# A change to a kernel

A Trainium2 kernel in raw Bass. Each change is traced through the code before it is run; then its result is given, and at the end why.

## The inputs

The reference program's inputs, by name, type and shape:

~~~text
dense_ctx: float32 [2048, 16]
ids: int32 [2048, 27]
tbl_0: float32 [1250, 128]
tbl_1: float32 [1250, 128]
tbl_2: float32 [125000, 128]
tbl_3: float32 [1250, 128]
tbl_4: float32 [1000, 128]
tbl_5: float32 [1000, 128]
tbl_6: float32 [12500, 128]
tbl_7: float32 [1250, 128]
tbl_8: float32 [1000, 128]
tbl_9: float32 [12500, 128]
tbl_10: float32 [1000, 128]
tbl_11: float32 [1000, 128]
tbl_12: float32 [12500, 128]
tbl_13: float32 [1250, 128]
tbl_14: float32 [1250, 128]
tbl_15: float32 [1250, 128]
tbl_16: float32 [12500, 128]
tbl_17: float32 [1000, 128]
tbl_18: float32 [12500, 128]
tbl_19: float32 [12500, 128]
tbl_20: float32 [1000, 128]
tbl_21: float32 [12500, 128]
tbl_22: float32 [1250, 128]
tbl_23: float32 [1000, 128]
tbl_24: float32 [1000, 128]
tbl_25: float32 [1000, 128]
tbl_26: float32 [12500, 128]
W_top1: float32 [367, 512]
b_top1: float32 [512]
W_top2: float32 [512, 256]
b_top2: float32 [256]
W_top3: float32 [256, 1]
~~~

## The kernel

This version passes the check below.

~~~python
import concourse.bass as bass
from concourse import mybir
from contextlib import ExitStack
import numpy as np
P = 128
FEATURES = 27
DIM = 128
DENSE = 16
MACRO = 2 * P
N_ONE_HOT = 11
GATHER_ALL = (1, 3, 5, 7)
GROUP = 4
PIECE = 32
def feature_order(table_rows):
    one_hot = sorted(range(len(table_rows)), key=lambda f: (table_rows[f], f))[:N_ONE_HOT]
    return [f for f in range(len(table_rows)) if f not in one_hot], one_hot
def row_groups(t):
    ng = FEATURES - N_ONE_HOT
    return [(f, GROUP) for f in range(0, ng, GROUP)] + [(FEATURES - 1, 1)] * (t // 2 in GATHER_ALL)
def pair_blocks():
    return [(1, 0, 8, 0, 8, 8), (1, 0, 16, 0, 8, 16), (1, 0, 24, 0, 2, 24), (3, 8, 4, 0, 4, 4), (6, 4, 2, 0, 2, 2),
            (13, 2, 1, 0, 1, 1), (26, 1, 0, 0, 1, 1)]
def pair_rows(order):
    rows = []
    for count, step, r0, c0, height, width in pair_blocks():
        for b in range(count):
            for r in range(height):
                for c in range(width):
                    j, i = order[b * step + r0 + r + 1], order[b * step + c0 + c]
                    rows.append(max(i, j) * (max(i, j) - 1) // 2 + min(i, j))
    assert sorted(rows) == list(range(FEATURES * (FEATURES - 1) // 2))
    return rows
def build(nc, dense_t, index_t, ids_t, tables, w1, b1, w2, b2, w3, out):
    f32, f32r, i32 = mybir.dt.float32, mybir.dt.float32r, mybir.dt.int32
    ALU, ACT = mybir.AluOpType, mybir.ActivationFunctionType
    gathered, one_hot = feature_order([t.shape[0] for t in tables])
    NG, NO = len(gathered), len(one_hot)
    order = gathered + one_hot
    MACROS = ids_t.shape[0]
    LAST = MACROS - 1
    TILES = 2 * MACROS
    ROWS_P = 125
    CHUNKS = [tables[f].shape[0] // ROWS_P for f in one_hot]
    WIDTHS = sorted(set(CHUNKS))
    HID1, HID2 = w2.shape
    NJ = FEATURES - 1
    BLOCK = 32
    QUADS = P // 4
    BANK = 512
    QB = QUADS // 2
    PAIRS = FEATURES * NJ // 2
    KC = 3
    K_PAIRS = PAIRS - 2 * P
    K_LAST = K_PAIRS + DENSE + 1
    N1, N2 = HID1 // P, HID2 // P
    TG = NG // GROUP
    RING = 7
    SLOTS = 3
    HOTS = 4
    BANKS = 4
    GROUPS = [(k, 2) for k in range(0, NO - 1, 2)] + [(NO - 1, 1)]
    NGR = len(GROUPS)
    UNITS = [CHUNKS[k] // 2 for k, n in GROUPS]
    PIECES = [2 * n * MACRO // PIECE for k, n in GROUPS]
    assert NG == TG * GROUP and all(CHUNKS[k] == CHUNKS[k + n - 1] for k, n in GROUPS)
    assert all(tables[f].shape[0] == ROWS_P * c for f, c in zip(one_hot, CHUNKS)) and N2 == 2
    EARLY = NGR - 1
    looks = [(m, g) for m in range(MACROS) for g in range(NGR) if g < EARLY or m not in GATHER_ALL]
    look_no = {x: i for i, x in enumerate(looks)}
    first_unit, units = {}, 0
    for m, g in looks:
        first_unit[m, g] = units
        units += UNITS[g]
    turns = [(t, g) for t in range(TILES) for g in range(len(row_groups(t)))]
    turn_no = {x: i for i, x in enumerate(turns)}
    index_at, rows_due, columns, counts = [], [], 0, [0] * RING
    for i, (t, g) in enumerate(turns):
        index_at.append(columns)
        columns += row_groups(t)[g][1]
        counts[i % RING] += 16 * row_groups(t)[g][1]
        rows_due.append(counts[i % RING])
    bank_uses = [("look", 0, g) for g in range(EARLY)]
    for m in range(MACROS):
        for h in range(2):
            bank_uses += [("turn", 2 * m + h, g) for g in range(len(row_groups(2 * m + h)))]
            after = [(m, 4)] * (m > 0) + [(m, 5), (m + 1, 0), (m + 1, 1)] if h == 0 else [(m + 1, 2), (m + 1, 3)]
            bank_uses += [("look", *x) for x in after if x in look_no]
    use_of = {u: i for i, u in enumerate(bank_uses)}
    ctx = ExitStack()
    with ctx:
        def sb(name, shape, dt=f32):
            return ctx.enter_context(nc.sbuf_tensor(name, shape, dt))
        def sem(name):
            return ctx.enter_context(nc.semaphore(name))
        ident = sb("ident", [P, P])
        shifts = {w: sb(f"shifts{w}", [P, 2]) for w in WIDTHS}
        table_hi = [sb(f"table_hi{k}", [P, CHUNKS[k], DIM], f32r) for k in range(NO)]
        table_lo = [sb(f"table_lo{k}", [P, CHUNKS[k], DIM], f32r) for k in range(NO)]
        index = sb("index", [P, columns], i32)
        rows = [sb(f"rows{r}", [P, GROUP * DIM]) for r in range(RING)]
        id_rows = [sb(f"id_rows{s}", [P, 2 * MACRO], i32) for s in range(2)]
        shifted = [sb(f"shifted{s}", [P, max(PIECES) + 1, PIECE + 2]) for s in range(2)]
        hot = [sb(f"hot{s}", [P, (max(PIECES) + 1) * PIECE], f32r) for s in range(HOTS)]
        emb = [sb(f"emb{s}", [P, QUADS, 4, FEATURES]) for s in range(SLOTS)]
        byj = sb("byj", [P, 2, NJ, BLOCK])
        feats = sb("feats", [P, 2, PAIRS])
        feats_t = sb("feats_t", [P, KC, MACRO])
        w1_sb = sb("w1_sb", [P, KC, HID1])
        w2_sb = sb("w2_sb", [P, N1, HID2])
        b2_sb = sb("b2_sb", [P, N2])
        w3_sb = sb("w3_sb", [P, N2])
        h1 = sb("h1", [P, N1, MACRO])
        h2 = sb("h2", [P, N2, MACRO])
        ones = sb("ones", [P, 1])
        weighed_h2 = sb("weighed_h2", [P, MACRO])
        y_row = sb("y_row", [1, MACRO])
        places = [emb[2][:, :, :, :].rearrange("p q s f -> p (q s f)")[:, i * 1024:(i + 1) * 1024] for i in range(3)]
        places += [byj[:, :, :, :].rearrange("p h j i -> p (h j i)"), h1[:, :, :].rearrange("p n b -> p (n b)"),
                   w1_sb[:, :, :].rearrange("p c n -> p (c n)"), w2_sb[:, :, :].rearrange("p c n -> p (c n)")]
        PLACE = [0, 1, 2, 3, 4, 5, 6, 0, 4, 6, 5]
        coming = [places[PLACE[k]][0:ROWS_P, 0:CHUNKS[k] * DIM].rearrange("p (c d) -> p c d", c=CHUNKS[k])
                  for k in range(NO)]
        look = [ctx.enter_context(nc.psum_tensor(f"look{i}", [P, BANK], f32)) for i in range(BANKS)]
        prod = ctx.enter_context(nc.psum_tensor("prod", [P, 2, BANK], f32))
        mlp = [ctx.enter_context(nc.psum_tensor(f"mlp{i}", [P, BANK], f32)) for i in range(2)]
        tail_banks = [[mlp[1], mlp[0], mlp[0], mlp[1]], [look[0], look[1], look[2], look[3]]]
        zeroed = sem("zeroed")
        consts_made = sem("consts_made")
        pads_set = sem("pads_set")
        weights_in = sem("weights_in")
        table_in = [sem(f"table_in{k}") for k in range(NO)]
        hi_made = sem("hi_made")
        lo_made = sem("lo_made")
        index_in = sem("index_in")
        rows_in = [sem(f"rows_in{r}") for r in range(RING)]
        ids_in = [sem(f"ids_in{s}") for s in range(2)]
        ids_shifted = sem("ids_shifted")
        hot_made = sem("hot_made")
        hot_used = sem("hot_used")
        turned_rows = sem("turned_rows")
        look_read = sem("look_read")
        prod_full = sem("prod_full")
        blocks_turned = sem("blocks_turned")
        pairs_packed = sem("pairs_packed")
        dense_in = sem("dense_in")
        turned_full, turned_read = sem("turned_full"), sem("turned_read")
        l1_full, l1_read = sem("l1_full"), sem("l1_read")
        l2_full, l2_read = sem("l2_full"), sem("l2_read")
        h2_half_weighed = sem("h2_half_weighed")
        h2_weighed = sem("h2_weighed")
        l3_full, l3_read = sem("l3_full"), sem("l3_read")
        y_out = sem("y_out")
        N_WEIGHTS = KC + 4
        N_CONSTS = len(WIDTHS) + 3
        block = ctx.enter_context(nc.Block())
        @block.sync
        def _(sp):
            def load_table(k):
                if PLACE[k] in PLACE[:k]:
                    sp.wait_ge(lo_made, PLACE.index(PLACE[k]) + 1)
                rows_of = tables[one_hot[k]].rearrange("(p c) d -> p c d", c=CHUNKS[k])
                for lo, hi in ((0, 112), (112, ROWS_P)):
                    sp.dma_start(coming[k][lo:hi, :, :], rows_of[lo:hi, :, :]).then_inc(table_in[k], 16)
            def load_ids(m, g):
                if (m, g) not in look_no:
                    return
                k, n = GROUPS[g]
                use = look_no[m, g]
                if use >= 2:
                    sp.wait_ge(ids_shifted, use - 1)
                sp.dma_start(id_rows[use % 2][:, 0:n * MACRO].rearrange("p (f b) -> p f b", f=n),
                             ids_t[m:m + 1, k:k + n, :].broadcast_to([P, n, MACRO])).then_inc(ids_in[use % 2], 16)
            def load_weights():
                for c in range(KC):
                    n = P if c < KC - 1 else K_LAST - 1
                    sp.dma_start(w1_sb[0:n, c, :], w1[c * P:c * P + n, :]).then_inc(weights_in, 16)
                sp.dma_start(w1_sb[K_LAST - 1:K_LAST, KC - 1, :], b1).then_inc(weights_in, 16)
                sp.dma_start(w2_sb[:, :, :], w2.rearrange("(c p) n -> p c n", p=P)).then_inc(weights_in, 16)
                sp.dma_start(b2_sb[:, :], b2).then_inc(weights_in, 16)
                sp.dma_start(w3_sb[:, :], w3).then_inc(weights_in, 16)
            def store_y(u):
                sp.wait_ge(l3_read, u + 1)
                sp.dma_start(out[u * MACRO:(u + 1) * MACRO, :].rearrange("b o -> o b"),
                             y_row[0:1, :]).then_inc(y_out, 16)
            def store_last_y(h):
                sp.wait_ge(l3_read, LAST + h + 1)
                at = LAST * MACRO + h * P
                sp.dma_start(out[at:at + P, :].rearrange("b o -> o b"),
                             y_row[0:1, h * P:(h + 1) * P]).then_inc(y_out, 16)
            for g in range(EARLY):
                load_ids(0, g)
                load_table(2 * g)
                load_table(2 * g + 1)
            load_table(NO - 1)
            load_ids(0, EARLY)
            for g in range(NGR):
                load_ids(1, g)
            sp.wait_ge(lo_made, NO)
            load_weights()
            for m in range(2, MACROS):
                load_ids(m, 0)
                for g in range(1, NGR):
                    load_ids(m, g)
                if m >= 3:
                    store_y(m - 3)
            store_y(LAST - 2)
            store_y(LAST - 1)
            store_last_y(0)
            store_last_y(1)
            sp.wait_ge(y_out, 16 * (MACROS + 1))
        @block.gpsimd
        def _(pool):
            nc.gpsimd.memset(ident[:, :], 0.0).then_inc(zeroed, 1)
            for w in WIDTHS:
                nc.gpsimd.iota(shifts[w][:, :], pattern=[[-(w // 2), 2]], base=0, channel_multiplier=-w,
                               allow_small_or_imprecise_dtypes=True).then_inc(consts_made, 1)
            for s in range(2):
                nc.gpsimd.memset(shifted[s][:, max(PIECES), :], 0.0).then_inc(consts_made, 1)
            pool.wait_ge(zeroed, 1)
            nc.gpsimd.affine_select(out=ident[:, :], in_=ident[:, :], compare_op=ALU.not_equal, fill=1.0,
                                    base=0, pattern=[[-1, P]], channel_multiplier=1).then_inc(consts_made, 1)
            pool.wait_ge(index_in, 16)
            for use, (t, g) in enumerate(turns):
                r = use % RING
                if use >= RING:
                    pool.wait_ge(turned_rows, use - RING + 1)
                first, n = row_groups(t)[g]
                for i in range(n):
                    at = index_at[use] + i
                    nc.gpsimd.indirect_dma_start(
                        out=rows[r][:, i * DIM:(i + 1) * DIM], out_offset=None, in_=tables[order[first + i]],
                        in_offset=bass.IndirectOffsetOnAxis(ap=index[:, at:at + 1], axis=0),
                    ).then_inc(rows_in[r], 16)
        @block.tensor
        def _(pe):
            pe.wait_ge(consts_made, N_CONSTS)
            pe.wait_ge(pads_set, 3)
            def open_bank(use):
                i = use_of[use]
                if i >= BANKS:
                    pe.wait_ge(look_read, i - BANKS + 1)
                return look[i % BANKS]
            def turn_rows(t, first=0, last=None):
                for g in range(first, len(row_groups(t)) if last is None else last):
                    use = turn_no[t, g]
                    bank = open_bank(("turn", t, g))
                    pe.wait_ge(rows_in[use % RING], rows_due[use])
                    for i in range(row_groups(t)[g][1]):
                        done = nc.tensor.transpose(bank[:, i * P:(i + 1) * P], rows[use % RING][:, i * DIM:(i + 1) * DIM],
                                                   ident[:, :])
                    done.then_inc(turned_rows, 1)
            def look_up(m, g, t=None, quads=()):
                k, n = GROUPS[g]
                bank = open_bank(("look", m, g))
                if m == 0:
                    pe.wait_ge(lo_made, k + n)
                for u in range(UNITS[g]):
                    x = first_unit[m, g] + u
                    pe.wait_ge(hot_made, x + 1)
                    for part in range(2):
                        c = part * UNITS[g] + u
                        for i in range(n):
                            at = (part * n + i) * MACRO
                            seen = hot[x % HOTS][0:ROWS_P, at:at + MACRO]
                            half = bank[:, i * MACRO:(i + 1) * MACRO]
                            nc.tensor.matmul(half, table_hi[k + i][0:ROWS_P, c, :], seen,
                                             start=(c == 0 and i == 0), stop=False, skip_group_check=True)
                            last = nc.tensor.matmul(half, table_lo[k + i][0:ROWS_P, c, :], seen,
                                                    start=False, stop=(c == CHUNKS[k] - 1), skip_group_check=True)
                    last.then_inc(hot_used, 1)
                    if quads and quads[u + 1] > quads[u]:
                        products(t, quads[u], quads[u + 1])
            def products(t, lo, hi):
                if lo == 0:
                    read = use_of["turn", t, len(row_groups(t)) - 1]
                    for g in (4, 5):
                        read = max(read, use_of.get(("look", t // 2, g), 0))
                    pe.wait_ge(look_read, read + 1)
                    if t > 0:
                        pe.wait_ge(blocks_turned, t)
                e = emb[t % SLOTS]
                for q in range(lo, hi):
                    bank = prod[:, q // QB, 0:NJ * QB].rearrange("p (j q) -> p j q", q=QB)
                    for s in range(4):
                        last = nc.tensor.matmul(bank[BLOCK * s:BLOCK * s + NJ, :, q % QB],
                                                e[:, q, s, 0:NJ], e[:, q, s, 1:FEATURES],
                                                start=True, stop=True, tile_position=(0, BLOCK * s))
                if hi == QUADS:
                    last.then_inc(prod_full, 1)
            def turn_chunk(c, h, bank, at):
                n = P if c < KC - 1 else K_PAIRS
                return nc.tensor.transpose(bank[0:n, at:at + P], feats[:, h, c * P:c * P + n], ident[:, :])
            def layer1_units(bank, at, n, lo, hi):
                for c in range(KC):
                    k = P if c < KC - 1 else K_LAST
                    done = nc.tensor.matmul(bank[:, at:at + hi - lo], w1_sb[0:k, c, n * P:(n + 1) * P],
                                            feats_t[0:k, c, lo:hi], start=(c == 0), stop=(c == KC - 1))
                return done
            def layer2_units(bank, at, n, lo, hi):
                for c in range(N1):
                    done = nc.tensor.matmul(bank[:, at:at + hi - lo], w2_sb[:, c, n * P:(n + 1) * P],
                                            h1[:, c, lo:hi], start=(c == 0), stop=(c == N1 - 1))
                return done
            def turn_feats(u):
                pe.wait_ge(pairs_packed, u + 1)
                if u > 0:
                    pe.wait_ge(l2_read, u)
                for c in (0, 1):
                    for h in range(2):
                        last = turn_chunk(c, h, mlp[0], c * MACRO + h * P)
                last.then_inc(turned_full, 1)
                if u > 0:
                    pe.wait_ge(l3_read, u)
                for h in range(2):
                    last = turn_chunk(2, h, mlp[1], h * P)
                last.then_inc(turned_full, 1)
            def layer1(u, t=None):
                pe.wait_ge(turned_read, u * 2 + 2)
                pe.wait_ge(dense_in, u * 16 + 16)
                if u == 0:
                    pe.wait_ge(weights_in, 16 * N_WEIGHTS)
                for n in range(N1):
                    last = layer1_units(mlp[n // 2], (n % 2) * MACRO, n, 0, MACRO)
                    if n % 2 == 1:
                        last.then_inc(l1_full, 1)
                    if t is not None:
                        products(t, n * QUADS // N1, (n + 1) * QUADS // N1)
            def layer2(u):
                pe.wait_ge(l1_read, u * 2 + 2)
                for n in range(N2):
                    last = layer2_units(mlp[0], n * MACRO, n, 0, MACRO)
                last.then_inc(l2_full, 1)
            def layer3(u):
                pe.wait_ge(h2_weighed, u + 1)
                nc.tensor.matmul(mlp[1][0:1, 0:MACRO], ones[:, :], weighed_h2[:, :],
                                 start=True, stop=True).then_inc(l3_full, 1)
            def turn_tail(h):
                pe.wait_ge(pairs_packed, LAST + h + 1)
                for c in range(KC):
                    last = turn_chunk(c, h, tail_banks[h][0], c * P)
                last.then_inc(turned_full, 1)
            def layer1_tail(h, t=None):
                pe.wait_ge(turned_read, LAST * 2 + h + 1)
                if h == 0:
                    pe.wait_ge(dense_in, LAST * 16 + 16)
                    pe.wait_ge(l2_read, LAST)
                for n in range(N1):
                    last = layer1_units(tail_banks[h][1], n * P, n, h * P, (h + 1) * P)
                    if n == N1 - 1:
                        last.then_inc(l1_full, 1)
                    if t is not None:
                        products(t, n * QUADS // N1, (n + 1) * QUADS // N1)
            def layer2_tail(h):
                pe.wait_ge(l1_read, LAST * 2 + h + 1)
                for n in range(N2):
                    last = layer2_units(tail_banks[h][2], n * P, n, h * P, (h + 1) * P)
                last.then_inc(l2_full, 1)
            def layer3_tail(h):
                pe.wait_ge(l2_read, LAST + h + 1)
                if h == 0:
                    pe.wait_ge(l3_read, LAST)
                for c in range(N2):
                    last = nc.tensor.matmul(tail_banks[h][3][0:1, 0:P], w3_sb[:, c:c + 1], h2[:, c, h * P:(h + 1) * P],
                                            start=(c == 0), stop=(c == N2 - 1))
                last.then_inc(l3_full, 1)
            FIRST_QUADS = (0, 0, 8, 8, 16)
            THEN_QUADS = (16, 16, 24, 24, 32)
            def macro(m):
                turn_rows(2 * m)
                if m > 0:
                    look_up(m, 4)
                if (m, 5) in look_no:
                    look_up(m, 5)
                if m > 1:
                    layer3(m - 2)
                if m < LAST:
                    look_up(m + 1, 0, 2 * m, FIRST_QUADS)
                if m > 0:
                    turn_feats(m - 1)
                if m < LAST:
                    look_up(m + 1, 1, 2 * m, THEN_QUADS)
                if m > 0:
                    layer1(m - 1, 2 * m if m == LAST else None)
                turn_rows(2 * m + 1, 0, None if m < LAST else TG - 1)
                if m > 0:
                    layer2(m - 1)
                if m < LAST:
                    look_up(m + 1, 2, 2 * m + 1, FIRST_QUADS)
                    look_up(m + 1, 3, 2 * m + 1, THEN_QUADS)
            for g in range(EARLY):
                look_up(0, g)
            for m in range(MACROS):
                macro(m)
            turn_rows(TILES - 1, TG - 1)
            turn_tail(0)
            layer1_tail(0, TILES - 1)
            layer3(LAST - 1)
            layer2_tail(0)
            turn_tail(1)
            layer1_tail(1)
            layer3_tail(0)
            layer2_tail(1)
            layer3_tail(1)
        @block.scalar
        def _(act):
            def load_dense(u):
                if u > 0:
                    act.wait_ge(l1_full, u * 2)
                act.dma_start(feats_t[K_PAIRS:K_PAIRS + DENSE, KC - 1, :],
                              dense_t[:, u * MACRO:(u + 1) * MACRO]).then_inc(dense_in, 16)
            def round_table(k):
                act.wait_ge(table_in[k], 32)
                nc.scalar.copy(table_hi[k][0:ROWS_P, :, :], coming[k]).then_inc(hi_made, 1)
            def copy_turned(t, first=0, last=None):
                for g in range(first, len(row_groups(t)) if last is None else last):
                    f, n = row_groups(t)[g]
                    act.wait_ge(turned_rows, turn_no[t, g] + 1)
                    nc.scalar.copy(emb[t % SLOTS][:, :, :, f:f + n].rearrange("p q s f -> p s q f"),
                                   look[use_of["turn", t, g] % BANKS][:, 0:n * P].rearrange("p (f s q) -> p s q f", s=4, q=QUADS)
                                   ).then_inc(look_read, 1)
            def shift_ids(m, g):
                k, n = GROUPS[g]
                if (m, g) not in look_no:
                    return
                use = look_no[m, g]
                act.wait_ge(ids_in[use % 2], 16 * (use // 2 + 1))
                if use >= 2:
                    before = looks[use - 2]
                    act.wait_ge(hot_made, first_unit[before] + UNITS[before[1]])
                ids = id_rows[use % 2][0:ROWS_P, 0:n * MACRO].rearrange("p (a b) -> p a b", b=PIECE)
                for part in range(2):
                    lo, hi = part * PIECES[g] // 2, (part + 1) * PIECES[g] // 2
                    done = nc.scalar.activation(shifted[use % 2][0:ROWS_P, lo:hi, 0:PIECE], ids, ACT.Identity,
                                                bias=shifts[CHUNKS[k]][0:ROWS_P, part:part + 1])
                done.then_inc(ids_shifted, 1)
            def copy_looked_up(m, g):
                k, n = GROUPS[g]
                act.wait_ge(hot_used, first_unit[m, g] + UNITS[g])
                bank = look[use_of["look", m, g] % BANKS][:, 0:n * MACRO].rearrange("p (f b) -> p f b", f=n)
                for h in range(2):
                    done = nc.scalar.copy(
                        emb[(2 * m + h) % SLOTS][:, :, :, NG + k:NG + k + n].rearrange("p q s f -> p s q f"),
                        bank[:, :, h * P:(h + 1) * P].rearrange("p f (s q) -> p s q f", s=4))
                done.then_inc(look_read, 1)
            def relu1(u):
                for i in range(2):
                    act.wait_ge(l1_full, u * 2 + i + 1)
                    nc.scalar.activation(h1[:, 2 * i:2 * i + 2, :].rearrange("p n b -> p (n b)"),
                                         mlp[i][:, :], ACT.Relu).then_inc(l1_read, 1)
            def relu2(u):
                act.wait_ge(l2_full, u + 1)
                if u > 0:
                    act.wait_ge(h2_weighed, u)
                else:
                    act.wait_ge(weights_in, 16 * N_WEIGHTS)
                for n in range(N2):
                    done = nc.scalar.activation(h2[:, n, :], mlp[0][:, n * MACRO:(n + 1) * MACRO], ACT.Relu,
                                                bias=b2_sb[:, n:n + 1])
                done.then_inc(l2_read, 1)
            def relu1_tail(h):
                act.wait_ge(l1_full, LAST * 2 + h + 1)
                nc.scalar.activation(h1[:, :, h * P:(h + 1) * P],
                                     tail_banks[h][1][:, :].rearrange("p (n b) -> p n b", n=N1),
                                     ACT.Relu).then_inc(l1_read, 1)
            def relu2_tail(h):
                act.wait_ge(h2_weighed, LAST)
                act.wait_ge(l2_full, LAST + h + 1)
                for n in range(N2):
                    done = nc.scalar.activation(h2[:, n, h * P:(h + 1) * P], tail_banks[h][2][:, n * P:(n + 1) * P],
                                                ACT.Relu, bias=b2_sb[:, n:n + 1])
                done.then_inc(l2_read, 1)
            def macro(m):
                copy_turned(2 * m, 0, 3)
                if m > 0:
                    shift_ids(m + 1, 0)
                copy_turned(2 * m, 3)
                if m == 0:
                    round_table(NO - 1)
                else:
                    copy_looked_up(m, 4)
                shift_ids(m + 1, 1)
                if (m, 5) in look_no:
                    copy_looked_up(m, 5)
                if m < LAST:
                    shift_ids(m + 1, 2)
                    shift_ids(m + 1, 3)
                    act.wait_ge(prod_full, 2 * m + 1)
                    copy_looked_up(m + 1, 0)
                    copy_looked_up(m + 1, 1)
                if m > 0:
                    relu1(m - 1)
                    load_dense(m)
                copy_turned(2 * m + 1, 0, None if m < LAST else TG - 1)
                if m > 0:
                    relu2(m - 1)
                if m < LAST:
                    shift_ids(m + 1, 4)
                    copy_looked_up(m + 1, 2)
                    shift_ids(m + 1, 5)
                    copy_looked_up(m + 1, 3)
            act.dma_start(index[:, :], index_t).then_inc(index_in, 16)
            act.wait_ge(pads_set, 3)
            act.wait_ge(consts_made, N_CONSTS)
            load_dense(0)
            shift_ids(0, 0)
            round_table(0)
            round_table(1)
            shift_ids(0, 1)
            round_table(2)
            round_table(3)
            shift_ids(0, 2)
            round_table(4)
            round_table(5)
            copy_looked_up(0, 0)
            shift_ids(0, 3)
            round_table(6)
            round_table(7)
            copy_looked_up(0, 1)
            shift_ids(0, 4)
            round_table(8)
            round_table(9)
            copy_looked_up(0, 2)
            shift_ids(0, 5)
            copy_looked_up(0, 3)
            shift_ids(1, 0)
            copy_looked_up(0, 4)
            for m in range(MACROS):
                macro(m)
            copy_turned(TILES - 1, TG - 1)
            relu1_tail(0)
            relu2_tail(0)
            relu1_tail(1)
            relu2_tail(1)
        @block.vector
        def _(dve):
            nc.vector.memset(prod[:, :, :], 0.0).then_inc(pads_set, 1)
            nc.vector.memset(feats_t[96:P, KC - 1, :], 1.0).then_inc(pads_set, 1)
            nc.vector.memset(ones[:, :], 1.0).then_inc(pads_set, 1)
            dve.wait_ge(consts_made, N_CONSTS)
            def make_rest(k):
                dve.wait_ge(hi_made, k + 1)
                nc.vector.tensor_tensor(table_lo[k][0:ROWS_P, :, :], coming[k],
                                        table_hi[k][0:ROWS_P, :, :].bitcast(f32), ALU.subtract).then_inc(lo_made, 1)
            def make_hot(m, g, first=0, last=None):
                use = look_no[m, g]
                if first == 0:
                    dve.wait_ge(ids_shifted, use + 1)
                pieces = PIECES[g] + (1 if m > 0 else 0)
                for u in range(first, UNITS[g] if last is None else last):
                    x = first_unit[m, g] + u
                    if x >= HOTS:
                        dve.wait_ge(hot_used, x - HOTS + 1)
                    nc.vector.tensor_scalar(hot[x % HOTS][0:ROWS_P, 0:pieces * PIECE].rearrange("p (a b) -> p a b", b=PIECE),
                                            shifted[use % 2][0:ROWS_P, 0:pieces, 0:PIECE],
                                            float(u), None, ALU.is_equal).then_inc(hot_made, 1)
            def copy_feats_t(u):
                dve.wait_ge(turned_full, u * 2 + 1)
                nc.vector.tensor_copy(feats_t[:, 0:2, :].rearrange("p c b -> p (c b)"), mlp[0][:, :]).then_inc(turned_read, 1)
                dve.wait_ge(turned_full, u * 2 + 2)
                nc.vector.tensor_copy(feats_t[0:K_PAIRS, 2, :], mlp[1][0:K_PAIRS, 0:MACRO]).then_inc(turned_read, 1)
            def copy_tail(h):
                dve.wait_ge(turned_full, LAST * 2 + h + 1)
                bank = tail_banks[h][0]
                nc.vector.tensor_copy(feats_t[:, 0:2, h * P:(h + 1) * P],
                                      bank[:, 0:2 * P].rearrange("p (c b) -> p c b", c=2))
                nc.vector.tensor_copy(feats_t[0:K_PAIRS, 2, h * P:(h + 1) * P],
                                      bank[0:K_PAIRS, 2 * P:3 * P]).then_inc(turned_read, 1)
            def turn_blocks(t):
                dve.wait_ge(prod_full, t + 1)
                if t >= 2:
                    dve.wait_ge(pairs_packed, t // 2)
                nc.vector.transpose(byj[:, t % 2, :, :],
                                    prod[:, :, 0:NJ * QB].rearrange("p b (j q) -> p j b q", q=QB)
                                    ).then_inc(blocks_turned, 1)
            def pack_pairs(m, lo, hi):
                dve.wait_ge(blocks_turned, 2 * m + hi)
                if m > 0:
                    dve.wait_ge(turned_full, 2 * m)
                cells = byj[:, lo:hi, :, :].rearrange("p h j i -> p h (j i)")
                to = 0
                for count, step, r0, c0, height, width in pair_blocks():
                    at, size = r0 * BLOCK + c0, count * height * width
                    if count == 1:
                        part = byj[:, lo:hi, r0:r0 + height, c0:c0 + width]
                        packed = feats[:, lo:hi, to:to + size].rearrange("p h (r c) -> p h r c", r=height)
                    elif height == 1:
                        part = cells[:, :, at:NJ * BLOCK:step * (BLOCK + 1)]
                        packed = feats[:, lo:hi, to:to + size]
                    else:
                        span = step * (BLOCK + 1)
                        part = cells[:, :, 0:count * span].rearrange("p h (b x) -> p h b x", x=span)
                        part = part[:, :, :, r0 * BLOCK:(r0 + height) * BLOCK]
                        part = part.rearrange("p h b (r i) -> p h b r i", i=BLOCK)[:, :, :, :, c0:c0 + width]
                        packed = feats[:, lo:hi, to:to + size].rearrange("p h (b r c) -> p h b r c", b=count, r=height)
                    done = nc.vector.tensor_copy(packed, part)
                    to += size
                done.then_inc(pairs_packed, 1)
            def weigh_h2(u):
                dve.wait_ge(l2_read, u + 1)
                if u > 0:
                    dve.wait_ge(l3_full, u)
                nc.vector.tensor_scalar(weighed_h2[:, :], h2[:, 0, :], w3_sb[:, 0:1], None, ALU.mult
                                        ).then_inc(h2_half_weighed, 1)
                dve.wait_ge(h2_half_weighed, u + 1)
                nc.vector.scalar_tensor_tensor(weighed_h2[:, :], h2[:, 1, :], w3_sb[:, 1:2], weighed_h2[:, :],
                                               ALU.mult, ALU.add).then_inc(h2_weighed, 1)
            def copy_y(u):
                dve.wait_ge(l3_full, u + 1)
                if u > 0:
                    dve.wait_ge(y_out, u * 16)
                nc.vector.tensor_copy(y_row[0:1, :], mlp[1][0:1, 0:MACRO]).then_inc(l3_read, 1)
            def copy_tail_y(h):
                dve.wait_ge(l3_full, LAST + h + 1)
                if h == 0:
                    dve.wait_ge(y_out, LAST * 16)
                nc.vector.tensor_copy(y_row[0:1, h * P:(h + 1) * P], tail_banks[h][3][0:1, 0:P]).then_inc(l3_read, 1)
            def macro(m):
                if m > 0:
                    make_hot(m, 4, 3)
                else:
                    make_rest(NO - 1)
                if (m, 5) in look_no:
                    make_hot(m, 5)
                if m < LAST:
                    make_hot(m + 1, 0)
                if m > 1:
                    copy_y(m - 2)
                if m > 0:
                    pack_pairs(m - 1, 0, 2)
                if m == LAST:
                    return
                make_hot(m + 1, 1)
                if m > 0:
                    copy_feats_t(m - 1)
                make_hot(m + 1, 2, 0, 3)
                turn_blocks(2 * m)
                make_hot(m + 1, 2, 3)
                make_hot(m + 1, 3, 0, 3)
                if m > 0:
                    weigh_h2(m - 1)
                make_hot(m + 1, 3, 3)
                make_hot(m + 1, 4, 0, 3)
                turn_blocks(2 * m + 1)
            for g in range(EARLY):
                make_hot(0, g, 0, 2)
                make_rest(2 * g)
                make_rest(2 * g + 1)
                make_hot(0, g, 2)
            for m in range(MACROS):
                macro(m)
            copy_feats_t(LAST - 1)
            turn_blocks(TILES - 2)
            pack_pairs(LAST, 0, 1)
            copy_tail(0)
            weigh_h2(LAST - 1)
            turn_blocks(TILES - 1)
            pack_pairs(LAST, 1, 2)
            copy_y(LAST - 1)
            copy_tail(1)
            copy_tail_y(0)
            copy_tail_y(1)
def kernel(**inputs):
    import concourse.bacc as bacc
    from concourse.bass_utils import run_bass_kernel_spmd
    nc = bacc.Bacc("TRN2", target_bir_lowering=False, num_devices=1)
    arrays = {}
    def give(name, array):
        array = np.ascontiguousarray(array)
        arrays[f"in_{name}"] = array
        return nc.dram_tensor(f"in_{name}", array.shape, mybir.dt.from_np(array.dtype), kind="ExternalInput").ap()
    tables = [np.asarray(inputs[f"tbl_{f}"]) for f in range(FEATURES)]
    gathered, one_hot = feature_order([t.shape[0] for t in tables])
    w1 = np.asarray(inputs["W_top1"])
    pairs = FEATURES * (FEATURES - 1) // 2
    rows = pair_rows(gathered + one_hot) + list(range(pairs, w1.shape[0]))
    ids = np.asarray(inputs["ids"])
    out = nc.dram_tensor("out_0", (ids.shape[0], 1), mybir.dt.float32, kind="ExternalOutput").ap()
    ids_t = ids[:, one_hot].reshape(-1, MACRO, len(one_hot)).transpose(0, 2, 1)
    order = gathered + one_hot
    index_t = np.stack([ids[t * P:(t + 1) * P, order[f + i]] for t in range(len(ids) // P)
                        for f, n in row_groups(t) for i in range(n)], axis=1)
    build(nc, give("dense_t", np.asarray(inputs["dense_ctx"]).T), give("index_t", index_t), give("ids_t", ids_t),
          [give(f"tbl_{f}", t) for f, t in enumerate(tables)],
          give("w1", w1[rows]), give("b1", np.asarray(inputs["b_top1"]).reshape(1, -1)),
          give("w2", inputs["W_top2"]), give("b2", np.asarray(inputs["b_top2"]).reshape(-1, P).T),
          give("w3", np.asarray(inputs["W_top3"]).reshape(-1, P).T), out)
    return run_bass_kernel_spmd(nc, [arrays], core_ids=[0]).results[0]["out_0"]
~~~

## The check

Each version is built for the chip and then run in the instruction-level simulator with its race detector on. The run must end, and the outputs must be finite and agree with the reference within bounds. A version can fail by a data race, a semaphore race, a deadlock, NaN or inf, wrong values, a read of memory that it has not written, or a refusal by the build. The simulator fills memory that was never written with NaN and refuses most reads of bytes that still belong to an earlier tile.

## Change 1, to the kernel above

~~~diff
--- before.py
+++ after.py
@@ -64,8 +64,8 @@
     PIECES = [2 * n * MACRO // PIECE for k, n in GROUPS]
     assert NG == TG * GROUP and all(CHUNKS[k] == CHUNKS[k + n - 1] for k, n in GROUPS)
     assert all(tables[f].shape[0] == ROWS_P * c for f, c in zip(one_hot, CHUNKS)) and N2 == 2
-    EARLY = NGR - 1
-    looks = [(m, g) for m in range(MACROS) for g in range(NGR) if g < EARLY or m not in GATHER_ALL]
+    EARLY = 4
+    looks = [(m, g) for m in range(MACROS) for g in range(NGR) if g < NGR - 1 or m not in GATHER_ALL]
     look_no = {x: i for i, x in enumerate(looks)}
     first_unit, units = {}, 0
     for m, g in looks:
@@ -83,7 +83,7 @@
     for m in range(MACROS):
         for h in range(2):
             bank_uses += [("turn", 2 * m + h, g) for g in range(len(row_groups(2 * m + h)))]
-            after = [(m, 4)] * (m > 0) + [(m, 5), (m + 1, 0), (m + 1, 1)] if h == 0 else [(m + 1, 2), (m + 1, 3)]
+            after = [(m, 4), (m, 5), (m + 1, 0), (m + 1, 1)] if h == 0 else [(m + 1, 2), (m + 1, 3)]
             bank_uses += [("look", *x) for x in after if x in look_no]
     use_of = {u: i for i, u in enumerate(bank_uses)}
     ctx = ExitStack()
@@ -114,12 +114,14 @@
         ones = sb("ones", [P, 1])
         weighed_h2 = sb("weighed_h2", [P, MACRO])
         y_row = sb("y_row", [1, MACRO])
-        places = [emb[2][:, :, :, :].rearrange("p q s f -> p (q s f)")[:, i * 1024:(i + 1) * 1024] for i in range(3)]
+        places = [emb[2][:, :, :, :].rearrange("p q s f -> p (q s f)")[:, i * 1024:] for i in range(3)]
         places += [byj[:, :, :, :].rearrange("p h j i -> p (h j i)"), h1[:, :, :].rearrange("p n b -> p (n b)"),
                    w1_sb[:, :, :].rearrange("p c n -> p (c n)"), w2_sb[:, :, :].rearrange("p c n -> p (c n)")]
-        PLACE = [0, 1, 2, 3, 4, 5, 6, 0, 4, 6, 5]
+        PLACE = [0, 1, 2, 3, 4, 5, 6, 0, 1, 3, 2]
         coming = [places[PLACE[k]][0:ROWS_P, 0:CHUNKS[k] * DIM].rearrange("p (c d) -> p c d", c=CHUNKS[k])
                   for k in range(NO)]
+        first_ids = feats_t[0:NGR, 0:2, :].bitcast(i32).rearrange("p c b -> p (c b)")
+        first_ids_f = feats[:, :, :].rearrange("p h i -> p (h i)")[0:NGR, 0:2 * MACRO]
         look = [ctx.enter_context(nc.psum_tensor(f"look{i}", [P, BANK], f32)) for i in range(BANKS)]
         prod = ctx.enter_context(nc.psum_tensor("prod", [P, 2, BANK], f32))
         mlp = [ctx.enter_context(nc.psum_tensor(f"mlp{i}", [P, BANK], f32)) for i in range(2)]
@@ -133,6 +135,9 @@
         lo_made = sem("lo_made")
         index_in = sem("index_in")
         rows_in = [sem(f"rows_in{r}") for r in range(RING)]
+        first_ids_in = sem("first_ids_in")
+        first_ids_cast = sem("first_ids_cast")
+        ids_spread = sem("ids_spread")
         ids_in = [sem(f"ids_in{s}") for s in range(2)]
         ids_shifted = sem("ids_shifted")
         hot_made = sem("hot_made")
@@ -166,7 +171,7 @@
                     return
                 k, n = GROUPS[g]
                 use = look_no[m, g]
-                if use >= 2:
+                if use >= NGR + 2:
                     sp.wait_ge(ids_shifted, use - 1)
                 sp.dma_start(id_rows[use % 2][:, 0:n * MACRO].rearrange("p (f b) -> p f b", f=n),
                              ids_t[m:m + 1, k:k + n, :].broadcast_to([P, n, MACRO])).then_inc(ids_in[use % 2], 16)
@@ -187,12 +192,10 @@
                 at = LAST * MACRO + h * P
                 sp.dma_start(out[at:at + P, :].rearrange("b o -> o b"),
                              y_row[0:1, h * P:(h + 1) * P]).then_inc(y_out, 16)
-            for g in range(EARLY):
-                load_ids(0, g)
-                load_table(2 * g)
-                load_table(2 * g + 1)
-            load_table(NO - 1)
-            load_ids(0, EARLY)
+            sp.dma_start(first_ids, ids_t.rearrange("m f b -> (m f b)")[0:NGR * 2 * MACRO].rearrange("(g i) -> g i", g=NGR)
+                         ).then_inc(first_ids_in, 16)
+            for k in range(NO):
+                load_table(k)
             for g in range(NGR):
                 load_ids(1, g)
             sp.wait_ge(lo_made, NO)
@@ -222,6 +225,8 @@
             pool.wait_ge(index_in, 16)
             for use, (t, g) in enumerate(turns):
                 r = use % RING
+                if (t, g) == (1, 0):
+                    pool.wait_ge(index_in, 32)
                 if use >= RING:
                     pool.wait_ge(turned_rows, use - RING + 1)
                 first, n = row_groups(t)[g]
@@ -240,6 +245,11 @@
                 if i >= BANKS:
                     pe.wait_ge(look_read, i - BANKS + 1)
                 return look[i % BANKS]
+            def spread_ids(g):
+                if g >= 2:
+                    pe.wait_ge(ids_shifted, g - 1)
+                nc.tensor.matmul(prod[:, g % 2, :], ident[0:NGR, g:g + 1].broadcast_to([NGR, P]), first_ids_f,
+                                 start=True, stop=True).then_inc(ids_spread, 1)
             def turn_rows(t, first=0, last=None):
                 for g in range(first, len(row_groups(t)) if last is None else last):
                     use = turn_no[t, g]
@@ -278,6 +288,8 @@
                     pe.wait_ge(look_read, read + 1)
                     if t > 0:
                         pe.wait_ge(blocks_turned, t)
+                    else:
+                        pe.wait_ge(ids_shifted, NGR)
                 e = emb[t % SLOTS]
                 for q in range(lo, hi):
                     bank = prod[:, q // QB, 0:NJ * QB].rearrange("p (j q) -> p j q", q=QB)
@@ -367,8 +379,7 @@
             THEN_QUADS = (16, 16, 24, 24, 32)
             def macro(m):
                 turn_rows(2 * m)
-                if m > 0:
-                    look_up(m, 4)
+                look_up(m, 4)
                 if (m, 5) in look_no:
                     look_up(m, 5)
                 if m > 1:
@@ -387,8 +398,12 @@
                 if m < LAST:
                     look_up(m + 1, 2, 2 * m + 1, FIRST_QUADS)
                     look_up(m + 1, 3, 2 * m + 1, THEN_QUADS)
+            pe.wait_ge(first_ids_cast, 1)
+            spread_ids(0)
+            spread_ids(1)
             for g in range(EARLY):
                 look_up(0, g)
+                spread_ids(g + 2)
             for m in range(MACROS):
                 macro(m)
             turn_rows(TILES - 1, TG - 1)
@@ -423,11 +438,15 @@
                 if (m, g) not in look_no:
                     return
                 use = look_no[m, g]
-                act.wait_ge(ids_in[use % 2], 16 * (use // 2 + 1))
+                if m > 0:
+                    act.wait_ge(ids_in[use % 2], 16 * ((use - NGR) // 2 + 1))
+                else:
+                    act.wait_ge(ids_spread, g + 1)
                 if use >= 2:
                     before = looks[use - 2]
                     act.wait_ge(hot_made, first_unit[before] + UNITS[before[1]])
-                ids = id_rows[use % 2][0:ROWS_P, 0:n * MACRO].rearrange("p (a b) -> p a b", b=PIECE)
+                ids = id_rows[use % 2][:, :] if m > 0 else prod[:, g % 2, :]
+                ids = ids[0:ROWS_P, 0:n * MACRO].rearrange("p (a b) -> p a b", b=PIECE)
                 for part in range(2):
                     lo, hi = part * PIECES[g] // 2, (part + 1) * PIECES[g] // 2
                     done = nc.scalar.activation(shifted[use % 2][0:ROWS_P, lo:hi, 0:PIECE], ids, ACT.Identity,
@@ -471,13 +490,14 @@
                 done.then_inc(l2_read, 1)
             def macro(m):
                 copy_turned(2 * m, 0, 3)
-                if m > 0:
+                if m == 0:
+                    round_table(NO - 1)
+                else:
                     shift_ids(m + 1, 0)
                 copy_turned(2 * m, 3)
                 if m == 0:
-                    round_table(NO - 1)
-                else:
-                    copy_looked_up(m, 4)
+                    shift_ids(m + 1, 0)
+                copy_looked_up(m, 4)
                 shift_ids(m + 1, 1)
                 if (m, 5) in look_no:
                     copy_looked_up(m, 5)
@@ -498,7 +518,8 @@
                     copy_looked_up(m + 1, 2)
                     shift_ids(m + 1, 5)
                     copy_looked_up(m + 1, 3)
-            act.dma_start(index[:, :], index_t).then_inc(index_in, 16)
+            for lo, hi in ((0, NG), (NG, columns)):
+                act.dma_start(index[:, lo:hi], index_t[:, lo:hi]).then_inc(index_in, 16)
             act.wait_ge(pads_set, 3)
             act.wait_ge(consts_made, N_CONSTS)
             load_dense(0)
@@ -518,12 +539,10 @@
             copy_looked_up(0, 1)
             shift_ids(0, 4)
             round_table(8)
+            copy_looked_up(0, 2)
             round_table(9)
-            copy_looked_up(0, 2)
             shift_ids(0, 5)
             copy_looked_up(0, 3)
-            shift_ids(1, 0)
-            copy_looked_up(0, 4)
             for m in range(MACROS):
                 macro(m)
             copy_turned(TILES - 1, TG - 1)
@@ -536,6 +555,8 @@
             nc.vector.memset(prod[:, :, :], 0.0).then_inc(pads_set, 1)
             nc.vector.memset(feats_t[96:P, KC - 1, :], 1.0).then_inc(pads_set, 1)
             nc.vector.memset(ones[:, :], 1.0).then_inc(pads_set, 1)
+            dve.wait_ge(first_ids_in, 16)
+            nc.vector.tensor_copy(first_ids_f, first_ids).then_inc(first_ids_cast, 1)
             dve.wait_ge(consts_made, N_CONSTS)
             def make_rest(k):
                 dve.wait_ge(hi_made, k + 1)
@@ -641,7 +662,7 @@
                 make_hot(m + 1, 3, 3)
                 make_hot(m + 1, 4, 0, 3)
                 turn_blocks(2 * m + 1)
-            for g in range(EARLY):
+            for g in range(NGR - 1):
                 make_hot(0, g, 0, 2)
                 make_rest(2 * g)
                 make_rest(2 * g + 1)
~~~

### Trace

1. The diff in order.
 - `EARLY = 4`; `looks` keeps its range through `NGR - 1`.
 - `after` now lists `(0, 4)` in macro 0.
 - emb[2] places become open-ended; `PLACE` changes for tables 8, 9, 10.
 - New views: `first_ids` (on feats_t) and `first_ids_f` (on feats).
 - New semaphores `first_ids_in`, `first_ids_cast`, `ids_spread`.
 - SP: macro 0's id broadcasts are replaced by one DMA; `load_ids` threshold becomes `NGR + 2`.
 - Pool: `index_in` is waited at 16, then at 32 before turn (1, 0).
 - PE: `spread_ids` into `prod`; `products` for t = 0 waits `ids_shifted`; look_up(0,4) moves into macro 0.
 - ACT: `shift_ids` reads prod for m = 0; copies and rounds are reordered; the index load is split in two.
 - DVE: a cast of the first ids; the early loop runs `NGR - 1` times.

2. Bank order. NO = 11, NGR = 6. `bank_uses` starts with look (0,0)..(0,3) at 0..3, turns (0,0)..(0,3) at 4..7, (0,4) at 8, (0,5) at 9, (1,0) at 10. PE issues the four early look-ups, `turn_rows(0)`, then (0,4), (0,5), (1,0). ACT reads in the same order: copies (0,0)..(0,3), `copy_turned(0, 0, 3)`, `copy_turned(0, 3)`, copy (0,4), copy (0,5). `look_read` counts therefore match, and from position 9 the list equals the old one, so the tail banks keep their places.

3. Places. Groups 0 to 3 need four units for `FIRST_QUADS`, hence 8 chunks or 1024 floats; group 4 fitted 1024 floats before. emb[2] holds 32·4·27 = 3456 floats, so place 2 has 1408, enough for 11 chunks. Table 10 fitted w1_sb's 3·512 = 1536 before. In place 2, 8 or 10 chunks fit and 12 would not. The open-ended slice suggests 10, but this stays unproved.
 Reuse: table 7 waits lo_made 1, table 8 waits 2, table 9 (byj) waits 4, table 10 waits 3. `make_rest` waits `hi_made`, so each count covers both readers. emb[2] is first overwritten by copy (1,0), after PE saw `lo_made` 11 in look_up(0,5). byj is overwritten later by DVE itself, in `turn_blocks(0)` behind its wait for `prod_full` 1, which PE raises after it saw `lo_made` 11. No overlap found.

4. First ids. ids_t's flat first 3072 values split into six rows of 512; row g holds features 2g and 2g+1 of macro 0. Row 5 holds feature 10 and then 256 values of macro 1, which `0:n * MACRO` never reads. The DMA fills feats_t[0:6, 0:2], disjoint from `feats_t[96:P, KC - 1, :]` and from the dense rows in chunk 2. DVE waits `first_ids_in` 16, casts into feats, and PE waits `first_ids_cast`. feats is next written by `pack_pairs(0)`, which follows `prod_full` and thus the spreads. Every byte is written before it is read.

5. Is the spread matmul legal? Stationary is [6, 128] from identity column g with step 0, moving is [6, 512] fp32, and the output `prod[:, g % 2, :]` is 512 fp32, one bank. Only row g contributes, so every partition receives that id row as an exact small integer. ident is covered by `consts_made`, the memset of prod by `pads_set`. The partition dimension is dim 0 in each operand. Nothing illegal shows.

6. prod reuse. spread_ids(2) waits `ids_shifted` 1, meaning shift (0,0) has read bank 0; spread 5 waits 4, meaning shift (0,3) has read bank 1. Products for t = 0 wait 6, all shifts. Rows 26..31 of each 32-row block now hold ids instead of zero. The transpose puts them in columns 26..31 of byj, but `pair_blocks` reads columns only up to 25, so the finite leftovers are unused.

7. Could ACT and PE block each other? Shift (0,2) needs spread 3 of six (`ids_spread` 3), issued after look_up(0,0), which needs lo_made 2; rounds 0 and 1 precede. Shift (0,3) needs look_up(0,1) and lo_made 4; rounds 2, 3 precede. Shift (0,4) needs lo_made 6; rounds 4, 5 precede. Shift (0,5) needs look_up(0,3) and lo_made 8; rounds 6, 7 precede. In macro 0, `turn_rows(0)` needs look_read up to 4, all supplied. Round 10 precedes the need for lo_made 11. Shift (1,1) waits the hots of (0,5): units run on four slots and PE drains them while ACT waits, needing only look_read 6. Products(0) need look_read 10, supplied before ACT waits `prod_full` 1. No cycle.

8. Later ids. (1,0) is use 6 and (1,1) use 7; their waits are `ids_in` 16 on slots 0 and 1. Use 8 waits `16 * 2`, and its load waits `ids_shifted` 7, i.e. use 6 consumed. NGR is even, so slot parity holds. Through the last macro the same subtraction of 6 applies.

9. The index load. ACT issues, back to back, `for lo, hi in ((0, NG), (NG, columns)):` with `.then_inc(index_in, 16)`: index[:, 0:16] and index[:, 16:columns], with no wait between. Both raise one semaphore to a total of 32. Pool does `pool.wait_ge(index_in, 16)` and starts gathering from index[:, 0:1]. Does 16 mean the first slice has landed?

10. The Trainium skill's page "DMA: Bandwidth & Descriptors" states that a DMA's 16 is made of increments from up to 16 engines finishing independently, that completion is not FIFO per issuing engine, and that two DMAs in flight sharing one semaphore let an early completion of the second fill the count for the first. Sixteen can thus be eight from one DMA and eight from the other, or all from the second. Issue order on the ACT queue does not close it.

11. Does any other line order them? Before turn (1, 0), `index_in` 32 is the full sum and safe, and index_at for (1,0) is 16. But the gathers of (0,0)..(0,3) read columns 0..15 after only the 16-wait. Those four turns use ring slots 0..3 with no `turned_rows` wait. Nothing else reaches Pool from the index load.

12. Is the pattern elsewhere in the kernel? `table_in[k]` takes two DMAs but is waited at 32. `weights_in` is waited at its full sum. `rows_in[r]` is waited at all increments of its ring use, and `ids_in` is split in two with `ids_shifted` gating reuse. The mid-count wait on `index_in` is new; the old code had one DMA and one 16.

13. Weighing. The certain structural defect is the wait at 16, which increments of either index DMA can meet; stale indices in the gathers are its consequence. The table 10 size is the only other open point. Look order, id spreading, prod reuse and places close. The forecast is a semaphore race on `index_in`, reported ahead of any wrong value.

Verdict before the run: it fails with a semaphore race (chance of passing: 12 in 100).

### Result

The version failed with a semaphore race.

~~~text
SemaphoreRace: Pool (I-193) waits for semaphore $117 index_in >= 16, which can be met by Activation (I-5439) (incremented it to 16) and also by Activation (I-5440) (incremented it to 32): on hardware the wait may pass after either.
~~~

## Trying a fix

Step 9 found it: Pool I-193 waits `index_in` >= 16, and either index DMA, Activation I-5439 or I-5440, can supply that count. Give each index DMA its own semaphore; merely waiting for 32 would abandon the early start on columns 0 to 15. Step 12's list shows no other partial wait.

~~~diff
--- before.py
+++ after.py
@@ -134,5 +134,5 @@
         hi_made = sem("hi_made")
         lo_made = sem("lo_made")
-        index_in = sem("index_in")
+        index_in = [sem(f"index_in{s}") for s in range(2)]
         rows_in = [sem(f"rows_in{r}") for r in range(RING)]
         first_ids_in = sem("first_ids_in")
@@ -223,9 +223,9 @@
             nc.gpsimd.affine_select(out=ident[:, :], in_=ident[:, :], compare_op=ALU.not_equal, fill=1.0,
                                     base=0, pattern=[[-1, P]], channel_multiplier=1).then_inc(consts_made, 1)
-            pool.wait_ge(index_in, 16)
+            pool.wait_ge(index_in[0], 16)
             for use, (t, g) in enumerate(turns):
                 r = use % RING
                 if (t, g) == (1, 0):
-                    pool.wait_ge(index_in, 32)
+                    pool.wait_ge(index_in[1], 16)
                 if use >= RING:
                     pool.wait_ge(turned_rows, use - RING + 1)
@@ -519,6 +519,6 @@
                     shift_ids(m + 1, 5)
                     copy_looked_up(m + 1, 3)
-            for lo, hi in ((0, NG), (NG, columns)):
-                act.dma_start(index[:, lo:hi], index_t[:, lo:hi]).then_inc(index_in, 16)
+            for s, (lo, hi) in enumerate(((0, NG), (NG, columns))):
+                act.dma_start(index[:, lo:hi], index_t[:, lo:hi]).then_inc(index_in[s], 16)
             act.wait_ge(pads_set, 3)
             act.wait_ge(consts_made, N_CONSTS)
~~~

Each semaphore now receives one DMA's 16, so `index_in[0]` covers columns 0 to 15, all that turns (0, 0) to (0, 3) read, and `index_in[1]` covers the rest before turn (1, 0). One more semaphore is a small cost. The remaining risk is a fault hidden behind the first, in the moved look-ups, the spread through `prod` or the table places; none was found on recounting, so a pass is likely. Chance of passing: 85 in 100.

The patched version passed the check.

The run confirms that the race is gone and that it hid no fault this check can see; the patched version was not run on a chip. The patch cures the fault: each Pool wait asks for all 16 of one DMA. It gives up no overlap and no part of the change; it takes one more semaphore. Its three hunks were run only together.

## Why change 1 failed

The rule is in the Trainium skill's "DMA: Bandwidth & Descriptors": two DMAs in flight on one semaphore can fill each other's count, and DMAs of one issuing engine need not complete in FIFO order. Before the change a single DMA made 16 the full sum, which protected the same Pool wait.

A chip would be exposed too: by that page a gather could read index columns that have not landed. How often it would happen was not run.

The trace in hindsight. The forecast was right. Steps 9 to 11 decided it, and they hold except for one clause of step 10, "or all from the second". Both index DMAs span 128 partitions and so use all 16 engines, and by that page an engine's increment lands only after that engine's earlier writes. The second DMA therefore cannot supply all sixteen before the first has supplied any. A mix such as eight and eight remains possible, and it is enough for the race.

Step 3 left one point open, that table 10 fits its place. Place 2 is emb[2] from 2048, and 3456 - 2048 = 1408 floats, or 11 chunks of 128, so the arithmetic holds. The count of 10 was only suggested by the open-ended slice in step 3, but the printed inputs give it: the eleventh one-hot table is `tbl_0`, [1250, 128], and 1250 / 125 = 10 chunks.

The patched version keeps that place, the spread of the first ids, the prod reuse and the bank order, so its pass settles those doubts for the check only.

To carry over. When several DMAs raise one semaphore, check for each wait that every increment it does not count is ordered after the wait, or after the increments that it counted. Where one is ordered after neither, wait for the full sum, add the missing order, or give the DMAs separate semaphores.
